# Four conditioned transformer layers with modulated norms, attention and MLPs

A Trainium2 kernel in Tile, and a series of changes to it. Each change is traced through the code, then its result is given.

The kernel holds the transposed activations in eight SBUF tiles `xT[g]`, each with 512 tokens of eight batches, and passes them through four layers of attention and MLP. `norm` for the next step is called from inside the current step through `ahead`; it forms the mean square on TensorE, takes the power on GpSimd and applies the conditioning scale and shift there. Attention builds scores in PSUM, writes the exponentials into block-diagonal tiles `pblk`, transposes them and multiplies them with values that carry a column of ones, and `residual` adds each result into `xT[g]`. The next layer's weights reuse the single slots of `wpool`, and its modulation tiles take slots of their two-slot tags in `sp` that the current layer's tiles leave free. Tile orders every access by its tracked reads, writes and slot releases, and PSUM uses all eight banks: three for `mm`, two for `ptp`, one for `pvp` and two accumulators.

## The inputs

The reference program's inputs, by name, type and shape:

~~~text
x: float32 [64, 64, 256]
cond_1024: float32 [64, 256]
mask_BxS_bk1: bool [64, 64]
L0_cond_norm1_w: float32 [256]
L0_cond_film1_w: float32 [256, 512]
L0_cond_film1_b: float32 [512]
L0_cond_q_w: float32 [256, 256]
L0_cond_q_b: float32 [256]
L0_cond_k_w: float32 [256, 256]
L0_cond_k_b: float32 [256]
L0_cond_v_w: float32 [256, 256]
L0_cond_v_b: float32 [256]
L0_cond_proj_w: float32 [256, 256]
L0_cond_proj_b: float32 [256]
L0_cond_norm2_w: float32 [256]
L0_cond_film2_w: float32 [256, 512]
L0_cond_film2_b: float32 [512]
L0_cond_mlp_w1: float32 [256, 1024]
L0_cond_mlp_b1: float32 [1024]
L0_cond_mlp_w2: float32 [1024, 256]
L0_cond_mlp_b2: float32 [256]
L1_cond_g1: float32 [256]
L1_cond_g2: float32 [256]
L1_cond_w_qkv: float32 [256, 768]
L1_cond_b_qkv: float32 [768]
L1_cond_w_ao: float32 [256, 256]
L1_cond_b_ao: float32 [256]
L1_cond_w_fc: float32 [256, 2048]
L1_cond_b_fc: float32 [2048]
L1_cond_w_fo: float32 [1024, 256]
L1_cond_b_fo: float32 [256]
L1_cond_w_t1: float32 [256, 512]
L1_cond_b_t1: float32 [512]
L1_cond_w_t2: float32 [256, 1024]
L1_cond_b_t2: float32 [1024]
L2_cond_W_mod: float32 [256, 1536]
L2_cond_b_mod: float32 [1536]
L2_cond_W_qkv: float32 [256, 3072]
L2_cond_W_out: float32 [1024, 256]
L2_cond_b_out: float32 [256]
L2_cond_W1: float32 [256, 1024]
L2_cond_b1: float32 [1024]
L2_cond_W2: float32 [1024, 256]
L2_cond_b2: float32 [256]
L3_cond_qkv_w: float32 [768, 256]
L3_cond_qkv_b: float32 [768]
L3_cond_proj_w: float32 [256, 256]
L3_cond_proj_b: float32 [256]
L3_cond_fc1_w: float32 [1024, 256]
L3_cond_fc1_b: float32 [1024]
L3_cond_fc2_w: float32 [256, 1024]
L3_cond_fc2_b: float32 [256]
L3_cond_ada_w: float32 [1536, 256]
L3_cond_ada_b: float32 [1536]
~~~

## The kernel

This version passes the check below.

~~~python
from contextlib import ExitStack
import concourse.bass as bass
import concourse.tile as tile
from concourse import mybir
from concourse._compat import with_exitstack
from concourse.masks import make_identity
F32 = mybir.dt.float32
U8 = mybir.dt.uint8
AF = mybir.ActivationFunctionType
ALU = mybir.AluOpType
AX = mybir.AxisListType
P = 128
B = 64
S = 64
D = 256
NT = B * S
NG = 8
GT = NT // NG
GB = B // NG
NP = GB // 2
MASKED = -1.0e9
VECTORS = [
    ("L0_cond_norm1_w", 2), ("L0_cond_film1_b", 4), ("L0_cond_q_b", 2), ("L0_cond_k_b", 2),
    ("L0_cond_v_b", 2), ("L0_cond_proj_b", 2), ("L0_cond_norm2_w", 2), ("L0_cond_film2_b", 4),
    ("L0_cond_mlp_b1", 8), ("L0_cond_mlp_b2", 2),
    ("L1_cond_g1", 2), ("L1_cond_g2", 2), ("L1_cond_b_qkv", 6), ("L1_cond_b_ao", 2),
    ("L1_cond_b_fc", 16), ("L1_cond_b_fo", 2), ("L1_cond_b_t1", 4), ("L1_cond_b_t2", 8),
    ("L2_cond_b_mod", 12), ("L2_cond_b_out", 2), ("L2_cond_b1", 8), ("L2_cond_b2", 2),
    ("L3_cond_qkv_b", 6), ("L3_cond_proj_b", 2), ("L3_cond_fc1_b", 8), ("L3_cond_fc2_b", 2),
    ("L3_cond_ada_b", 12),
]
COLUMN = {}
for _name, _n in VECTORS:
    COLUMN[_name] = sum(n for _, n in VECTORS[: len(COLUMN)])
NCOL = sum(n for _, n in VECTORS)
@with_exitstack
def cond_seq_kernel(ctx: ExitStack, tc: tile.TileContext, a: dict, out: bass.AP):
    nc = tc.nc
    PSUM = bass.MemoryType.PSUM
    const = ctx.enter_context(tc.tile_pool(name="const", bufs=1))
    wpool = ctx.enter_context(tc.tile_pool(name="wpool", bufs=1))
    sp = ctx.enter_context(tc.tile_pool(name="sp", bufs=2))
    mm = ctx.enter_context(tc.tile_pool(name="mm", bufs=3, space=PSUM))
    ptp = ctx.enter_context(tc.tile_pool(name="ptp", bufs=2, space=PSUM))
    pvp = ctx.enter_context(tc.tile_pool(name="pvp", bufs=1, space=PSUM))
    accp = ctx.enter_context(tc.tile_pool(name="accp", bufs=1, space=PSUM))
    cT = const.tile([P, 2, B], F32, name="cT")
    nc.sync.dma_start(cT, a["condT"].rearrange("(c p) b -> p c b", p=P))
    vec = const.tile([P, NCOL], F32, name="vec")
    nc.sync.dma_start(vec, a["vectors"])
    def col(name, j):
        return vec[:, COLUMN[name] + j : COLUMN[name] + j + 1]
    xT = []
    def load_x(g):
        t = const.tile([P, 2, GT], F32, name=f"xT{g}")
        nc.sync.dma_start(t, a["xT"][:, g * GT : (g + 1) * GT].rearrange("(c p) t -> p c t", p=P))
        xT.append(t)
    def load_w(tag, parts, k):
        n = sum(w.shape[1] for w in parts)
        t = wpool.tile([P, k, n], F32, tag=tag, name=tag)
        at = 0
        for w in parts:
            m = w.shape[1]
            nc.sync.dma_start(t[:, :, at : at + m], w.rearrange("(c p) f -> p c f", p=P))
            at += m
        return t
    ident = const.tile([P, P], F32, name="ident")
    make_identity(nc, ident)
    ones = const.tile([P, P], F32, name="ones")
    nc.gpsimd.memset(ones, 1.0)
    mean = const.tile([P, P], F32, name="mean")
    nc.gpsimd.memset(mean, 1.0 / D)
    neghalf = const.tile([P, NP], F32, name="neghalf")
    nc.gpsimd.memset(neghalf, -0.5)
    pblk = []
    for i in range(3):
        t = const.tile([P, 8, P], F32, name=f"pblk{i}")
        nc.gpsimd.memset(t, 0.0)
        pblk.append(t)
    kblk = [const.tile([P, 2, GT], F32, name=f"kblk{i}") for i in range(2)]
    turn = {"p": 0, "k": 0}
    def rotate(which, tiles):
        turn[which] += 1
        return tiles[turn[which] % len(tiles)]
    def mod_weights(w):
        tiles = []
        for at in range(0, w.shape[1], 512):
            t = sp.tile([P, 2, 512], F32, tag="modw", name="modw")
            nc.sync.dma_start(t, w[:, at : at + 512].rearrange("(c p) f -> p c f", p=P))
            tiles.append(t)
        return tiles
    def mod_column(tiles, rhs, j):
        ps = mm.tile([P, B], F32, tag="mm", name="modps")
        for c in range(2):
            nc.tensor.matmul(
                ps, lhsT=tiles[j // 4][:, c, (j % 4) * P : (j % 4 + 1) * P], rhs=rhs[:, c, :],
                start=(c == 0), stop=(c == 1),
            )
        return ps
    def mod_part(tiles, rhs, j, bias, name, plus_one=False, times=None):
        t = sp.tile([P, 2, B], F32, tag=name, name=name)
        for c in range(2):
            ps = mod_column(tiles, rhs, 2 * j + c)
            b = col(bias, 2 * j + c)
            if plus_one:
                nc.vector.tensor_scalar(t[:, c], ps, b, 1.0, ALU.add, ALU.add)
            else:
                nc.vector.tensor_scalar(t[:, c], ps, b, None, ALU.add)
            if times is not None:
                nc.vector.tensor_scalar(t[:, c], t[:, c], col(times, c), None, ALU.mult)
        return t
    def mods_0():
        r = []
        for n in (1, 2):
            w = mod_weights(a[f"L0_cond_film{n}_w"])
            bias = f"L0_cond_film{n}_b"
            r.append((
                mod_part(w, cT, 0, bias, f"ma{n}", True, f"L0_cond_norm{n}_w"),
                mod_part(w, cT, 1, bias, f"ms{n}"), None,
            ))
        return r
    def mods_1():
        w1 = mod_weights(a["L1_cond_w_t1"])
        glu = const.tile([P, 2, B], F32, name="m1glu")
        gate = const.tile([P, 2, B], F32, name="m1gate")
        for c in range(2):
            nc.scalar.activation(
                gate[:, c], mod_column(w1, cT, 2 + c), AF.Silu, bias=col("L1_cond_b_t1", 2 + c)
            )
            nc.vector.scalar_tensor_tensor(
                glu[:, c], mod_column(w1, cT, c), col("L1_cond_b_t1", c), gate[:, c],
                ALU.add, ALU.mult,
            )
        w2 = mod_weights(a["L1_cond_w_t2"])
        b = "L1_cond_b_t2"
        r = []
        for n in (1, 2):
            shift = mod_part(w2, glu, 2 * n - 2, b, f"ms{n}")
            scale = mod_part(w2, glu, 2 * n - 1, b, f"ma{n}", True, f"L1_cond_g{n}")
            r.append((scale, shift, None))
        return r
    silu_c = []
    def mods_23(weight, bias):
        if not silu_c:
            t = const.tile([P, 2, B], F32, name="siluc")
            nc.scalar.activation(t, cT, AF.Silu)
            silu_c.append(t)
        w = mod_weights(a[weight])
        r = []
        for n in range(2):
            shift = mod_part(w, silu_c[0], 3 * n, bias, f"ms{n + 1}")
            scale = mod_part(w, silu_c[0], 3 * n + 1, bias, f"ma{n + 1}", True)
            gate = mod_part(w, silu_c[0], 3 * n + 2, bias, f"mg{n + 1}")
            r.append((scale, shift, gate))
        return r
    def batches(t, g):
        return t[:, :, g * GB : (g + 1) * GB].unsqueeze(3).to_broadcast([P, 2, GB, S])
    def by_batch(t):
        return t.rearrange("p c (b s) -> p c b s", s=S)
    def norm(g, mod, eps, centred):
        scale, shift, _ = mod
        x = xT[g]
        h = sp.tile([P, 2, GT], F32, tag="h", name="h")
        if centred:
            mu = mm.tile([P, GT], F32, tag="mm", name="mu")
            for c in range(2):
                nc.tensor.matmul(mu, lhsT=mean, rhs=x[:, c], start=(c == 0), stop=(c == 1))
            nc.vector.tensor_tensor(h, x, mu.unsqueeze(1).to_broadcast([P, 2, GT]), ALU.subtract)
            x = h
        sq = sp.tile([P, 2, GT], F32, tag="sq", name="sq", bufs=1)
        nc.scalar.activation(sq, x, AF.Square)
        st = mm.tile([P, NP], F32, tag="mm", name="st")
        for t in range(NP):
            for c in range(2):
                nc.tensor.matmul(
                    st[:, t : t + 1], lhsT=sq[:, c, t * P : (t + 1) * P], rhs=mean[:, 0:1],
                    start=(c == 0), stop=(c == 1),
                )
        v = sp.tile([P, NP], F32, tag="v1", name="v1")
        nc.vector.tensor_scalar(v, st, float(eps), None, ALU.add)
        r = sp.tile([P, NP], F32, tag="r1", name="r1")
        nc.gpsimd.tensor_tensor(r, v, neghalf, ALU.pow)
        dg = sp.tile([P, NP, P], F32, tag="dg", name="dg", bufs=1)
        nc.vector.tensor_tensor(
            dg, ident.unsqueeze(1).to_broadcast([P, NP, P]),
            r.unsqueeze(2).to_broadcast([P, NP, P]), ALU.mult,
        )
        rb = mm.tile([P, GT], F32, tag="mm", name="rb")
        nc.tensor.matmul(rb, lhsT=ones, rhs=dg.rearrange("p a b -> p (a b)"), start=True, stop=True)
        nc.vector.tensor_tensor(h, x, rb.unsqueeze(1).to_broadcast([P, 2, GT]), ALU.mult)
        nc.gpsimd.tensor_tensor(by_batch(h), by_batch(h), batches(scale, g), ALU.mult)
        nc.gpsimd.tensor_tensor(by_batch(h), by_batch(h), batches(shift, g), ALU.add)
        return h
    def residual(g, m, acc, bias, gate):
        x = xT[g][:, m]
        if gate is None:
            nc.vector.scalar_tensor_tensor(x, acc, bias, x, ALU.add, ALU.add)
            return
        t = sp.tile([P, GT], F32, tag="tmp", name="res", bufs=1)
        nc.vector.scalar_tensor_tensor(
            t.rearrange("p (b s) -> p b s", s=S), acc.rearrange("p (b s) -> p b s", s=S), bias,
            gate[:, m, g * GB : (g + 1) * GB].unsqueeze(2).to_broadcast([P, GB, S]),
            ALU.add, ALU.mult,
        )
        nc.gpsimd.tensor_tensor(x, x, t, ALU.add)
    def project(w, at, h, name):
        ps = mm.tile([P, GT], F32, tag="mm", name=name)
        for c in range(2):
            nc.tensor.matmul(
                ps, lhsT=w[:, c, at : at + P], rhs=h[:, c], start=(c == 0), stop=(c == 1)
            )
        return ps
    def values(w, at, h, heads, dh):
        r = []
        for p in range(NP):
            v = sp.tile([P, heads, dh + 1], F32, tag="v", name="v", bufs=5)
            nc.gpsimd.memset(v[:, :, dh : dh + 1], 1.0)
            per = min(heads, 512 // dh)
            for first in range(0, heads, per):
                n = per * dh
                ps = mm.tile([P, n], F32, tag="mm", name="vps")
                for c in range(2):
                    nc.tensor.matmul(
                        ps, lhsT=h[:, c, p * P : (p + 1) * P],
                        rhs=w[:, c, at + first * dh : at + first * dh + n],
                        start=(c == 0), stop=(c == 1),
                    )
                nc.scalar.copy(
                    v[:, first : first + per, 0:dh], ps.rearrange("p (h d) -> p h d", d=dh)
                )
            r.append(v)
        return r
    def softmax_t(sc, n, scale, invalid=None):
        if invalid is not None:
            nc.vector.copy_predicated(
                sc, invalid.unsqueeze(1).to_broadcast([P, n, S]),
                fill.unsqueeze(1).to_broadcast([P, n, S]),
            )
        m = sp.tile([P, n], F32, tag="m", name="m")
        nc.vector.tensor_reduce(m, sc, AX.X, ALU.max)
        d = sp.tile([P, n, S], F32, tag="d", name="d")
        nc.vector.tensor_tensor(d, sc, m.unsqueeze(2).to_broadcast([P, n, S]), ALU.subtract)
        pb = rotate("p", pblk)
        for b in range(2):
            half = slice(b * S, (b + 1) * S)
            nc.scalar.activation(pb[half, 0:n, half], d[half], AF.Exp, scale=scale)
        pt = sp.tile([P, n, P], F32, tag="pt", name="pt")
        for first in range(0, n, 4):
            ps = ptp.tile([P, 4, P], F32, tag="pt", name="ptps")
            for j in range(4):
                nc.tensor.transpose(ps[:, j], pb[:, first + j], ident)
            if first:
                nc.vector.tensor_copy(pt[:, first : first + 4], ps)
            else:
                nc.scalar.copy(pt[:, first : first + 4], ps)
        return pt
    def weighted(pt, at, v, heads, dh, o):
        n = len(heads)
        ps = pvp.tile([P, n, dh + 1], F32, tag="pv", name="pv")
        for j, (vt, h) in enumerate(heads):
            nc.tensor.matmul(ps[:, j], lhsT=pt[:, at + j], rhs=v[vt][:, h], start=True, stop=True)
        r = sp.tile([P, n, 1], F32, tag="rs", name="rs")
        nc.vector.reciprocal(r, ps[:, :, dh : dh + 1])
        nc.vector.tensor_tensor(o, ps[:, :, 0:dh], r.to_broadcast([P, n, dh]), ALU.mult)
    def output(o, c, wo, acc, last, bias):
        ps = ptp.tile([P, NP, P], F32, tag="pt", name="ops")
        for p in range(NP):
            nc.tensor.transpose(ps[:, p], o[:, p], ident)
        oT = sp.tile([P, GT], F32, tag="oT", name="oT")
        flat = ps.rearrange("p a b -> p (a b)")
        if bias is None:
            nc.scalar.copy(oT, flat)
        else:
            nc.scalar.activation(oT, flat, AF.Identity, bias=bias)
        for m in range(2):
            nc.tensor.matmul(
                acc[m], lhsT=wo[:, c, m * P : (m + 1) * P], rhs=oT, start=(c == 0), stop=last
            )
    def accumulators():
        return [accp.tile([P, GT], F32, tag=f"acc{m}", name=f"acc{m}") for m in range(2)]
    def evacuate(ps, bias, name, tag):
        t = sp.tile([P, GT], F32, tag=tag, name=name)
        nc.scalar.activation(t, ps, AF.Identity, bias=bias)
        return t
    def attention_0(g, mod, h, w, wo, ahead):
        v = values(w, 512, h, 1, D)
        q = [evacuate(project(w, c * P, h, "q"), col("L0_cond_q_b", c), "q", "q") for c in range(2)]
        k = [evacuate(project(w, D + c * P, h, "k"), col("L0_cond_k_b", c), "k", "k") for c in range(2)]
        sc = mm.tile([P, NP, S], F32, tag="mm", name="sc")
        for p in range(NP):
            for b in range(2):
                at = slice((2 * p + b) * S, (2 * p + b + 1) * S)
                for c in range(2):
                    nc.tensor.matmul(
                        sc[b * S : (b + 1) * S, p], lhsT=q[c][:, at], rhs=k[c][:, at],
                        start=(c == 0), stop=(c == 1),
                    )
        pt = softmax_t(sc, NP, D ** -0.5)
        os = [sp.tile([P, NP, P], F32, tag="o", name="o") for _ in range(2)]
        for p in range(NP):
            ps = pvp.tile([P, D + 1], F32, tag="pv", name="pv")
            nc.tensor.matmul(ps, lhsT=pt[:, p], rhs=v[p][:, 0], start=True, stop=True)
            r = sp.tile([P, 1], F32, tag="rs", name="rs")
            nc.vector.reciprocal(r, ps[:, D : D + 1])
            for c in range(2):
                nc.vector.tensor_scalar(os[c][:, p], ps[:, c * P : (c + 1) * P], r, None, ALU.mult)
        ahead()
        acc = accumulators()
        for c in range(2):
            output(os[c], c, wo, acc, c == 1, col("L0_cond_v_b", c))
        for m in range(2):
            residual(g, m, acc[m], col("L0_cond_proj_b", m), None)
    def rope(t, name, tag):
        by = lambda u: u.rearrange("p (b s) -> p b s", s=S)
        wide = lambda u: u.unsqueeze(1).to_broadcast([P, GB, S])
        s = sp.tile([P, GT], F32, tag="tmp", name="rot", bufs=1)
        nc.vector.stream_shuffle(s, t, [i ^ 1 for i in range(32)])
        nc.gpsimd.tensor_tensor(by(s), by(s), wide(rope_t[:, S : 2 * S]), ALU.mult)
        r = sp.tile([P, GT], F32, tag=tag, name=name)
        nc.vector.tensor_tensor(by(r), by(t), wide(rope_t[:, 0:S]), ALU.mult)
        nc.gpsimd.tensor_tensor(r, r, s, ALU.add)
        return r
    def attention_16(g, layer, mod, h, w, wo, ahead):
        bias = "L1_cond_b_qkv" if layer == 1 else "L3_cond_qkv_b"
        v = values(w, 512, h, 16, 16)
        acc = accumulators()
        for c in range(2):
            qk = []
            for i, n in enumerate("qk"):
                ps = project(w, i * D + c * P, h, n)
                b = col(bias, 2 * i + c)
                if layer == 1:
                    qk.append(rope(evacuate(ps, b, n + "r", "qr"), n, n))
                else:
                    qk.append(evacuate(ps, b, n, n))
            q, k = qk
            if c == 1:
                ahead()
            o = sp.tile([P, NP, P], F32, tag="o", name="o")
            for p in range(NP):
                kb = rotate("k", kblk).rearrange("p b (h s) -> p b h s", s=S)
                nc.gpsimd.tensor_tensor(
                    kb,
                    k[:, p * P : (p + 1) * P].rearrange("p (b s) -> p b s", s=S)
                    .unsqueeze(2).to_broadcast([P, 2, 8, S]),
                    head_t.unsqueeze(1).unsqueeze(3).to_broadcast([P, 2, 8, S]), ALU.mult,
                )
                sc = mm.tile([P, 8, S], F32, tag="mm", name="sc")
                for b in range(2):
                    nc.tensor.matmul(
                        sc[b * S : (b + 1) * S],
                        lhsT=q[:, (2 * p + b) * S : (2 * p + b + 1) * S], rhs=kb[:, b],
                        start=True, stop=True,
                    )
                pt = softmax_t(sc, 8, 0.25, invalid[:, g * NP + p] if layer == 3 else None)
                weighted(
                    pt, 0, v, [(p, 8 * c + j) for j in range(8)], 16,
                    o[:, p].rearrange("p (h d) -> p h d", d=16),
                )
            output(o, c, wo, acc, c == 1, col(bias, 4 + c))
        end = "L1_cond_b_ao" if layer == 1 else "L3_cond_proj_b"
        for m in range(2):
            residual(g, m, acc[m], col(end, m), mod[2])
    def attention_2(g, mod, h, w, wo, ahead):
        v = values(w, 2048, h, 16, 64)
        acc = accumulators()
        for c in range(8):
            if c == 6:
                ahead()
            ps = project(w, c * P, h, "q")
            q = sp.tile([P, GT], F32, tag="q", name="q")
            nc.scalar.copy(q, ps)
            ps = project(w, 1024 + c * P, h, "k")
            kb = rotate("k", kblk)
            nc.scalar.copy(kb[0:64, 0], ps[0:64])
            nc.vector.tensor_copy(kb[64:128, 1], ps[64:128])
            sc = mm.tile([P, NP, 2, S], F32, tag="mm", name="sc")
            for p in range(NP):
                for b in range(2):
                    at = slice((2 * p + b) * S, (2 * p + b + 1) * S)
                    nc.tensor.matmul(
                        sc[b * S : (b + 1) * S, p], lhsT=q[:, at], rhs=kb[:, :, at],
                        start=True, stop=True,
                    )
            pt = softmax_t(sc.rearrange("p a h s -> p (a h) s"), 8, 0.125)
            o = sp.tile([P, NP, P], F32, tag="o", name="o")
            for two in range(2):
                weighted(
                    pt, 4 * two, v, [(2 * two + j // 2, 2 * c + j % 2) for j in range(4)], 64,
                    o[:, 2 * two : 2 * two + 2].rearrange("p a (h d) -> p (a h) d", d=64),
                )
            output(o, c, wo, acc, c == 7, None)
        for m in range(2):
            residual(g, m, acc[m], col("L2_cond_b_out", m), mod[2])
    def mlp(g, mod, h, w1, b1, w2, b2, func, ahead):
        acc = accumulators()
        for f in range(8):
            if f == 4:
                ahead()
            if func is None:
                gps = project(w1, 1024 + f * P, h, "gate")
                gate = sp.tile([P, GT], F32, tag="qr", name="gate")
                nc.scalar.activation(gate, gps, AF.Silu, bias=col(b1, 8 + f))
                ps = project(w1, f * P, h, "hid")
                hid = sp.tile([P, GT], F32, tag="hid", name="hid", bufs=3)
                nc.vector.scalar_tensor_tensor(hid, ps, col(b1, f), gate, ALU.add, ALU.mult)
            else:
                ps = project(w1, f * P, h, "hid")
                hid = sp.tile([P, GT], F32, tag="hid", name="hid", bufs=3)
                nc.scalar.activation(hid, ps, func, bias=col(b1, f))
            for m in range(2):
                nc.tensor.matmul(
                    acc[m], lhsT=w2[:, f, m * P : (m + 1) * P], rhs=hid,
                    start=(f == 0), stop=(f == 7),
                )
        for m in range(2):
            residual(g, m, acc[m], col(b2, m), mod[2])
    def attention_weights(layer):
        names = [
            [f"L0_cond_{n}_w" for n in "qkv"], ["L1_cond_w_qkv"], ["L2_cond_W_qkv"], ["L3_cond_qkv_w"]
        ][layer]
        o = ["L0_cond_proj_w", "L1_cond_w_ao", "L2_cond_W_out", "L3_cond_proj_w"][layer]
        return load_w("wqkv", [a[n] for n in names], 2), load_w("wo", [a[o]], a[o].shape[0] // P)
    def mlp_weights(layer):
        one = ["L0_cond_mlp_w1", "L1_cond_w_fc", "L2_cond_W1", "L3_cond_fc1_w"][layer]
        two = ["L0_cond_mlp_w2", "L1_cond_w_fo", "L2_cond_W2", "L3_cond_fc2_w"][layer]
        return load_w("w1", [a[one]], 2), load_w("w2", [a[two]], 8)
    NORMS = [(1e-6, False), (1.1920928955078125e-07, False), (1e-5, True), (1e-6, True)]
    MLP = [
        ("L0_cond_mlp_b1", "L0_cond_mlp_b2", AF.Gelu),
        ("L1_cond_b_fc", "L1_cond_b_fo", None),
        ("L2_cond_b1", "L2_cond_b2", AF.Gelu),
        ("L3_cond_fc1_b", "L3_cond_fc2_b", AF.Gelu_apprx_tanh),
    ]
    load_x(0)
    mods = mods_0()
    wa = attention_weights(0)
    for g in range(1, NG):
        load_x(g)
    wm = mlp_weights(0)
    rope_t = const.tile([P, 2 * S], F32, name="rope_t")
    nc.sync.dma_start(rope_t, a["rope"])
    head_t = const.tile([P, 8], F32, name="head_t")
    nc.sync.dma_start(head_t, a["heads"])
    keys = const.tile([P, B // 2, S], U8, name="keys")
    query = const.tile([P, B // 2], U8, name="query")
    for b in range(2):
        rows = a["mask"].rearrange("(p two) s -> two p s", two=2)[b]
        nc.sync.dma_start(
            keys[b * S : (b + 1) * S], rows.unsqueeze(0).to_broadcast([S, B // 2, S])
        )
        nc.sync.dma_start(
            query[b * S : (b + 1) * S], a["maskT"].rearrange("s (p two) -> two s p", two=2)[b]
        )
    invalid = const.tile([P, B // 2, S], U8, name="invalid")
    nc.vector.tensor_tensor(
        keys, keys, query.unsqueeze(2).to_broadcast([P, B // 2, S]), ALU.mult
    )
    nc.vector.tensor_scalar(invalid, keys, 0.0, None, ALU.is_equal)
    fill = const.tile([P, S], F32, name="fill")
    nc.gpsimd.memset(fill, MASKED / 0.25)
    mods = {0: mods}
    steps = [(layer, n, g) for layer in range(4) for n in range(2) for g in range(NG)]
    normed = {}
    def norm_of(i):
        if i < len(steps):
            layer, n, g = steps[i]
            normed[i] = norm(g, mods[layer][n], *NORMS[layer])
    norm_of(0)
    for i, (layer, n, g) in enumerate(steps):
        ahead = lambda: norm_of(i + 1)
        mod = mods[layer][n]
        if n == 0:
            if g == 0 and layer == 2:
                for t in kblk:
                    nc.gpsimd.memset(t[0:64, 1], 0.0)
                    nc.gpsimd.memset(t[64:128, 0], 0.0)
            if layer == 0:
                attention_0(g, mod, normed[i], *wa, ahead)
            elif layer == 2:
                attention_2(g, mod, normed[i], *wa, ahead)
            else:
                attention_16(g, layer, mod, normed[i], *wa, ahead)
            if g == NG - 1 and layer < 3:
                wa = attention_weights(layer + 1)
            continue
        b1, b2, func = MLP[layer]
        mlp(g, mod, normed[i], wm[0], b1, wm[1], b2, func, ahead)
        if layer == 3:
            nc.sync.dma_start(
                out[:, g * GT : (g + 1) * GT].rearrange("(c p) t -> p c t", p=P), xT[g]
            )
        elif g == 0:
            mods[layer + 1] = (
                mods_1() if layer == 0
                else mods_23("L2_cond_W_mod", "L2_cond_b_mod") if layer == 1
                else mods_23("L3_cond_ada_w", "L3_cond_ada_b")
            )
        elif g == NG - 1:
            wm = mlp_weights(layer + 1)
_MATRICES = [
    "L0_cond_film1_w", "L0_cond_q_w", "L0_cond_k_w", "L0_cond_v_w", "L0_cond_proj_w",
    "L0_cond_film2_w", "L0_cond_mlp_w1", "L0_cond_mlp_w2",
    "L1_cond_w_qkv", "L1_cond_w_ao", "L1_cond_w_fc", "L1_cond_w_fo", "L1_cond_w_t1", "L1_cond_w_t2",
    "L2_cond_W_mod", "L2_cond_W_qkv", "L2_cond_W_out", "L2_cond_W1", "L2_cond_W2",
]
_TRANSPOSED = [
    "L3_cond_qkv_w", "L3_cond_proj_w", "L3_cond_fc1_w", "L3_cond_fc2_w", "L3_cond_ada_w",
]
def _tables():
    import numpy as np
    f = np.float32(1.0) / np.float32(10000.0) ** (np.arange(0, 16, 2, dtype=np.float32) / np.float32(16))
    angle = np.arange(S, dtype=np.float32)[None, :] * f.astype(np.float32)[:, None]
    pair = (np.arange(P) % 16) // 2
    sign = np.where(np.arange(P) % 2 == 0, -1.0, 1.0).astype(np.float32)[:, None]
    cos = np.cos(angle).astype(np.float32)[pair]
    sin = np.sin(angle).astype(np.float32)[pair] * sign
    heads = (np.arange(P)[:, None] // 16 == np.arange(8)[None, :]).astype(np.float32)
    return np.concatenate([cos, sin], axis=1).astype(np.float32), heads
def kernel(**inputs):
    import numpy as np
    import concourse.bacc as bacc
    from concourse.bass_utils import run_bass_kernel_spmd
    given = {k: np.asarray(v) for k, v in inputs.items()}
    rope, heads = _tables()
    host = {
        "xT": given["x"].reshape(NT, D).T,
        "condT": given["cond_1024"].T,
        "mask": given["mask_BxS_bk1"],
        "maskT": given["mask_BxS_bk1"].T,
        "vectors": np.concatenate([given[n].reshape(k, P).T for n, k in VECTORS], axis=1),
        "rope": rope,
        "heads": heads,
    }
    host |= {n: given[n] for n in _MATRICES}
    host |= {n: given[n].T for n in _TRANSPOSED}
    nc = bacc.Bacc("TRN2", target_bir_lowering=False, num_devices=1)
    arrays, args = {}, {}
    for name, v in host.items():
        v = np.ascontiguousarray(v)
        arrays[f"in_{name}"] = v
        args[name] = nc.dram_tensor(
            f"in_{name}", v.shape, mybir.dt.from_np(v.dtype), kind="ExternalInput"
        ).ap()
    out = nc.dram_tensor("out_0", (D, NT), F32, kind="ExternalOutput").ap()
    with tile.TileContext(nc) as tc:
        cond_seq_kernel(tc, args, out)
    r = run_bass_kernel_spmd(nc, [arrays], core_ids=[0])
    y = np.asarray(r.results[0]["out_0"])
    return np.ascontiguousarray(y.T.reshape(B, S, D))
~~~

## The check

Each version is built for the chip and then run in the instruction-level simulator with its race detector on. The run must end, and the outputs must be finite and agree with the reference within bounds. A version can fail by a data race (a PSUM bank conflict among them), a semaphore race, a deadlock, NaN or inf, wrong values, a read of memory that it has not written, or a refusal by the build. The simulator fills memory that was never written with NaN and refuses most reads of bytes that still belong to an earlier tile. Tile gives a tile its slot at its first write; tiles of one tag take their slots in the order in which the code first writes them, while other ready work may be reordered; a deadlock over slots is found when the kernel is built.

## Change 1, to the kernel above

~~~diff
--- before.py
+++ after.py
@@ -282,7 +282,8 @@
         t = sp.tile([P, GT], F32, tag=tag, name=name)
         nc.scalar.activation(t, ps, AF.Identity, bias=bias)
         return t
-    def attention_0(g, mod, h, w, wo, ahead):
+    def attention_0(g, mod, w, wo):
+        h = norm(g, mod, 1e-6, False)
         v = values(w, 512, h, 1, D)
         q = [evacuate(project(w, c * P, h, "q"), col("L0_cond_q_b", c), "q", "q") for c in range(2)]
         k = [evacuate(project(w, D + c * P, h, "k"), col("L0_cond_k_b", c), "k", "k") for c in range(2)]
@@ -304,7 +305,6 @@
             nc.vector.reciprocal(r, ps[:, D : D + 1])
             for c in range(2):
                 nc.vector.tensor_scalar(os[c][:, p], ps[:, c * P : (c + 1) * P], r, None, ALU.mult)
-        ahead()
         acc = accumulators()
         for c in range(2):
             output(os[c], c, wo, acc, c == 1, col("L0_cond_v_b", c))
@@ -320,7 +320,8 @@
         nc.vector.tensor_tensor(by(r), by(t), wide(rope_t[:, 0:S]), ALU.mult)
         nc.gpsimd.tensor_tensor(r, r, s, ALU.add)
         return r
-    def attention_16(g, layer, mod, h, w, wo, ahead):
+    def attention_16(g, layer, mod, w, wo):
+        h = norm(g, mod, 1.1920928955078125e-07 if layer == 1 else 1e-6, layer == 3)
         bias = "L1_cond_b_qkv" if layer == 1 else "L3_cond_qkv_b"
         v = values(w, 512, h, 16, 16)
         acc = accumulators()
@@ -334,8 +335,6 @@
                 else:
                     qk.append(evacuate(ps, b, n, n))
             q, k = qk
-            if c == 1:
-                ahead()
             o = sp.tile([P, NP, P], F32, tag="o", name="o")
             for p in range(NP):
                 kb = rotate("k", kblk).rearrange("p b (h s) -> p b h s", s=S)
@@ -361,12 +360,11 @@
         end = "L1_cond_b_ao" if layer == 1 else "L3_cond_proj_b"
         for m in range(2):
             residual(g, m, acc[m], col(end, m), mod[2])
-    def attention_2(g, mod, h, w, wo, ahead):
+    def attention_2(g, mod, w, wo):
+        h = norm(g, mod, 1e-5, True)
         v = values(w, 2048, h, 16, 64)
         acc = accumulators()
         for c in range(8):
-            if c == 6:
-                ahead()
             ps = project(w, c * P, h, "q")
             q = sp.tile([P, GT], F32, tag="q", name="q")
             nc.scalar.copy(q, ps)
@@ -392,11 +390,10 @@
             output(o, c, wo, acc, c == 7, None)
         for m in range(2):
             residual(g, m, acc[m], col("L2_cond_b_out", m), mod[2])
-    def mlp(g, mod, h, w1, b1, w2, b2, func, ahead):
+    def mlp(g, mod, eps, centred, w1, b1, w2, b2, func):
+        h = norm(g, mod, eps, centred)
         acc = accumulators()
         for f in range(8):
-            if f == 4:
-                ahead()
             if func is None:
                 gps = project(w1, 1024 + f * P, h, "gate")
                 gate = sp.tile([P, GT], F32, tag="qr", name="gate")
@@ -425,12 +422,11 @@
         one = ["L0_cond_mlp_w1", "L1_cond_w_fc", "L2_cond_W1", "L3_cond_fc1_w"][layer]
         two = ["L0_cond_mlp_w2", "L1_cond_w_fo", "L2_cond_W2", "L3_cond_fc2_w"][layer]
         return load_w("w1", [a[one]], 2), load_w("w2", [a[two]], 8)
-    NORMS = [(1e-6, False), (1.1920928955078125e-07, False), (1e-5, True), (1e-6, True)]
     MLP = [
-        ("L0_cond_mlp_b1", "L0_cond_mlp_b2", AF.Gelu),
-        ("L1_cond_b_fc", "L1_cond_b_fo", None),
-        ("L2_cond_b1", "L2_cond_b2", AF.Gelu),
-        ("L3_cond_fc1_b", "L3_cond_fc2_b", AF.Gelu_apprx_tanh),
+        (1e-6, False, "L0_cond_mlp_b1", "L0_cond_mlp_b2", AF.Gelu),
+        (1.1920928955078125e-07, False, "L1_cond_b_fc", "L1_cond_b_fo", None),
+        (1e-5, True, "L2_cond_b1", "L2_cond_b2", AF.Gelu),
+        (1e-6, True, "L3_cond_fc1_b", "L3_cond_fc2_b", AF.Gelu_apprx_tanh),
     ]
     load_x(0)
     mods = mods_0()
@@ -459,44 +455,35 @@
     nc.vector.tensor_scalar(invalid, keys, 0.0, None, ALU.is_equal)
     fill = const.tile([P, S], F32, name="fill")
     nc.gpsimd.memset(fill, MASKED / 0.25)
-    mods = {0: mods}
-    steps = [(layer, n, g) for layer in range(4) for n in range(2) for g in range(NG)]
-    normed = {}
-    def norm_of(i):
-        if i < len(steps):
-            layer, n, g = steps[i]
-            normed[i] = norm(g, mods[layer][n], *NORMS[layer])
-    norm_of(0)
-    for i, (layer, n, g) in enumerate(steps):
-        ahead = lambda: norm_of(i + 1)
-        mod = mods[layer][n]
-        if n == 0:
-            if g == 0 and layer == 2:
-                for t in kblk:
-                    nc.gpsimd.memset(t[0:64, 1], 0.0)
-                    nc.gpsimd.memset(t[64:128, 0], 0.0)
+    for layer in range(4):
+        if layer == 2:
+            for t in kblk:
+                nc.gpsimd.memset(t[0:64, 1], 0.0)
+                nc.gpsimd.memset(t[64:128, 0], 0.0)
+        for g in range(NG):
             if layer == 0:
-                attention_0(g, mod, normed[i], *wa, ahead)
+                attention_0(g, mods[0], *wa)
             elif layer == 2:
-                attention_2(g, mod, normed[i], *wa, ahead)
+                attention_2(g, mods[0], *wa)
             else:
-                attention_16(g, layer, mod, normed[i], *wa, ahead)
-            if g == NG - 1 and layer < 3:
+                attention_16(g, layer, mods[0], *wa)
+        eps, centred, b1, b2, func = MLP[layer]
+        after = None
+        for g in range(NG):
+            mlp(g, mods[1], eps, centred, wm[0], b1, wm[1], b2, func)
+            if layer == 3:
+                nc.sync.dma_start(
+                    out[:, g * GT : (g + 1) * GT].rearrange("(c p) t -> p c t", p=P), xT[g]
+                )
+            elif g == 0:
                 wa = attention_weights(layer + 1)
-            continue
-        b1, b2, func = MLP[layer]
-        mlp(g, mod, normed[i], wm[0], b1, wm[1], b2, func, ahead)
-        if layer == 3:
-            nc.sync.dma_start(
-                out[:, g * GT : (g + 1) * GT].rearrange("(c p) t -> p c t", p=P), xT[g]
-            )
-        elif g == 0:
-            mods[layer + 1] = (
-                mods_1() if layer == 0
-                else mods_23("L2_cond_W_mod", "L2_cond_b_mod") if layer == 1
-                else mods_23("L3_cond_ada_w", "L3_cond_ada_b")
-            )
-        elif g == NG - 1:
+                after = (
+                    mods_1() if layer == 0
+                    else mods_23("L2_cond_W_mod", "L2_cond_b_mod") if layer == 1
+                    else mods_23("L3_cond_ada_w", "L3_cond_ada_b")
+                )
+        if layer < 3:
+            mods = after
             wm = mlp_weights(layer + 1)
 _MATRICES = [
     "L0_cond_film1_w", "L0_cond_q_w", "L0_cond_k_w", "L0_cond_v_w", "L0_cond_proj_w",
~~~

The change calls `norm` at the head of each attention and `mlp` function instead of one step ahead, and loads the next layer's attention weights and modulations after the first `mlp` group. Two things are to be checked: whether the tiles in `after` leave those of `mods[1]` intact until the last `mlp` group has read them, and whether each `norm` reads `xT[g]` after its last `residual`, with its layer's `eps` and `centred`.

`mod_part` allocates by `t = sp.tile([P, 2, B], F32, tag=name, name=name)`, and `sp` has `bufs=2`. Tags `ma1`, `ms1`, `ma2` and `ms2` receive one tile per layer; `mg1` and `mg2` receive one from each of the two `mods_23` calls. `after` therefore needs one slot per tag beside the one of `mods`. That slot is either unused or last read in the preceding layer, whose code is all earlier. `mods = after` stands behind the `g` loop, so all eight `mlp` calls read the old tiles. The `wqkv` and `wo` reloads at `g == 0` likewise wait only on the eight attention calls already written.

Each attention or `mlp` call ends with `residual` for `m` 0 and 1, both writing `xT[g]`. The next call for that `g` comes in the following loop and starts with `norm`, so its read is ordered after both writes. The constants are 1e-6 uncentred, 1.1920928955078125e-07 uncentred, 1e-5 centred and 1e-6 centred for layers 0 to 3, equal in both halves and to the removed `NORMS`.

Verdict: it passes the check.

Result: the version passed the check.

## Change 2, on top of change 1

~~~diff
--- before.py
+++ after.py
@@ -313,7 +313,7 @@
     def rope(t, name, tag):
         by = lambda u: u.rearrange("p (b s) -> p b s", s=S)
         wide = lambda u: u.unsqueeze(1).to_broadcast([P, GB, S])
-        s = sp.tile([P, GT], F32, tag="tmp", name="rot", bufs=1)
+        s = sp.tile([P, GT], F32, tag="rot", name="rot", bufs=1)
         nc.vector.stream_shuffle(s, t, [i ^ 1 for i in range(32)])
         nc.gpsimd.tensor_tensor(by(s), by(s), wide(rope_t[:, S : 2 * S]), ALU.mult)
         r = sp.tile([P, GT], F32, tag=tag, name=name)
~~~

The change gives the tile `s` in `rope` a tag of its own, `rot`, with one buffer, where it shared the tag `tmp` with the tile `t` of `residual`. Two things are to be checked: whether all pools, with one more slot in `sp`, fit in the usable bytes of an SBUF partition, and whether each `s` is released by its last reader before the next `rope` call writes the single `rot` slot.

`const` takes 32 KiB for `xT`, 12 for `pblk`, 8 for `kblk`, 4 for `keys` and `invalid`, and about 4.8 for the rest: 60.8 KiB. `wpool` takes 24 + 8 + 16 + 8 = 56. In `sp`, `modw` has 8, six modulation tags 6, `h` 8, `sq` 4, `dg` 2, `v` 20.31, `d` 4, `pt` 8, `oT`, `q`, `k`, `o` and `qr` 4 each, `hid` 6 and four small tags 0.25, which is 86.56. `tmp` and `rot` add 2 each: 90.56. The sum is 207.4 KiB. The Trainium skill's page "SBUF — State Buffer" gives about 208 usable, so the pools fit.

`s` is written by `stream_shuffle`, scaled in place on GpSimd and last read by `nc.gpsimd.tensor_tensor(r, r, s, ALU.add)`. The next `rope` call's shuffle waits for that add. The add needs only this call's `s` and `r`, and the slot of `r` waits only for an older `q` or `k` tile whose readers stand earlier. Each wait points back, so the one slot is handed over safely.

Verdict: it passes the check.

Result: the version passed the check.

## Change 3, on top of change 1

~~~diff
--- before.py
+++ after.py
@@ -187,6 +187,7 @@
         )
         rb = mm.tile([P, GT], F32, tag="mm", name="rb")
         nc.tensor.matmul(rb, lhsT=ones, rhs=dg.rearrange("p a b -> p (a b)"), start=True, stop=True)
+        h = sp.tile([P, 2, GT], F32, tag="h", name="h")
         nc.vector.tensor_tensor(h, x, rb.unsqueeze(1).to_broadcast([P, 2, GT]), ALU.mult)
         nc.gpsimd.tensor_tensor(by_batch(h), by_batch(h), batches(scale, g), ALU.mult)
         nc.gpsimd.tensor_tensor(by_batch(h), by_batch(h), batches(shift, g), ALU.add)
@@ -196,7 +197,7 @@
         if gate is None:
             nc.vector.scalar_tensor_tensor(x, acc, bias, x, ALU.add, ALU.add)
             return
-        t = sp.tile([P, GT], F32, tag="tmp", name="res", bufs=1)
+        t = sp.tile([P, GT], F32, tag="res", name="res", bufs=1)
         nc.vector.scalar_tensor_tensor(
             t.rearrange("p (b s) -> p b s", s=S), acc.rearrange("p (b s) -> p b s", s=S), bias,
             gate[:, m, g * GB : (g + 1) * GB].unsqueeze(2).to_broadcast([P, GB, S]),
~~~

The change allocates a second `h` in `norm` just before the multiply by `rb`, and moves the tile `t` of `residual` from tag `tmp` to tag `res`. Two things are to be checked: whether the two `h` tiles of a call get slots under `bufs=2` without a circular wait while `x` is still read, and whether `tmp` and `res` together fit in SBUF with all other tiles.

In an uncentred call the first `h` is never written, and a tile takes its slot at its first write, so only the second `h` occupies one. In a centred call the subtraction writes the first `h`, which becomes `x`; the multiply by `rb` reads it and writes the second. The first takes one of two slots, since the preceding centred call's `x` ended at its own multiply. The other slot may still hold the preceding step's returned `h`. Its readers are that step's `values` and `project` matmuls, earlier in the code. Their `mm` tiles are first written before this call's `mu`, `st` and `rb`, so they never wait on this call. The slot is released and `x` stays intact until the multiply has read it.

`h` still reserves 2 × 4 KiB. `tmp`, now used by `rope` alone, and `res` reserve 2 KiB each, which brings `sp` to 86.56 + 4 = 90.56 KiB. With about 60.8 for `const` and 56 for `wpool` the total is 207.4 of the 208 KiB usable, so the pools fit.

Verdict: it passes the check.

Result: the version passed the check.

## Change 4, on top of change 1

~~~diff
--- before.py
+++ after.py
@@ -165,8 +165,11 @@
             mu = mm.tile([P, GT], F32, tag="mm", name="mu")
             for c in range(2):
                 nc.tensor.matmul(mu, lhsT=mean, rhs=x[:, c], start=(c == 0), stop=(c == 1))
-            nc.vector.tensor_tensor(h, x, mu.unsqueeze(1).to_broadcast([P, 2, GT]), ALU.subtract)
-            x = h
+            xc = sp.tile([P, 2, GT], F32, tag="xc", name="xc", bufs=1)
+            nc.vector.tensor_tensor(
+                xc, x, mu.unsqueeze(1).to_broadcast([P, 2, GT]), ALU.subtract
+            )
+            x = xc
         sq = sp.tile([P, 2, GT], F32, tag="sq", name="sq", bufs=1)
         nc.scalar.activation(sq, x, AF.Square)
         st = mm.tile([P, NP], F32, tag="mm", name="st")
~~~

The change writes the centred input of `norm` to a new single-buffered tile `xc`, rather than to `h`, and reads it for the squares and the final multiply. Two things are to be checked: whether each `xc` is read for the last time before the next centred `norm` writes its slot, and whether all pools, with the slot of `xc` added to `sp`, fit in the usable bytes of an SBUF partition.

`xc` is written by the vector subtraction and has two readers, the `AF.Square` activation and the multiply by `rb`. Both stand in the same `norm` call, before the next centred call's subtraction. With `bufs=1` that subtraction waits for both, and neither depends on anything later, so the slot would be handed over in order.

A tile of `[P, 2, GT]` in F32 is 2 × 512 × 4 = 4096 bytes per partition, so the new tag reserves 4 KiB. The version it starts from has in `sp`: `modw` 8, six modulation tags 6, `h` 8, `sq` 4, `dg` 2, `tmp` 2, `v` 5 × 4160 bytes = 20.31, `d` 4, `pt` 8, five tags of 4 for `oT`, `q`, `k`, `o` and `qr`, `hid` 6, and 0.25 of small tiles: 88.56 KiB. `xc` makes it 92.56. `const` holds about 60.8 KiB and `wpool` 24 + 8 + 16 + 8 = 56. The Trainium skill's page "SBUF — State Buffer" leaves about 208 KiB after the descriptor scratch, hence about 91.2 for `sp`. The pool exceeds this by more than 1 KiB and cannot be placed.

Verdict: the build refuses it.

Result: the version was refused by the build.

~~~text
ValueError: Not enough space for pool "sp" with 92.5625 kb per partition, max_allocated=0 in MemoryType.SB. There was 91 kb per partition left
  Pool allocated at kernel.py:42
  line 537, in kernel: cond_seq_kernel(tc, args, out)
~~~

## Change 5, on top of change 1

~~~diff
--- before.py
+++ after.py
@@ -115,8 +115,8 @@
             w = mod_weights(a[f"L0_cond_film{n}_w"])
             bias = f"L0_cond_film{n}_b"
             r.append((
-                mod_part(w, cT, 0, bias, f"ma{n}", True, f"L0_cond_norm{n}_w"),
-                mod_part(w, cT, 1, bias, f"ms{n}"), None,
+                mod_part(w, cT, 0, bias, f"m0a{n}", True, f"L0_cond_norm{n}_w"),
+                mod_part(w, cT, 1, bias, f"m0s{n}"), None,
             ))
         return r
     def mods_1():
@@ -135,8 +135,8 @@
         b = "L1_cond_b_t2"
         r = []
         for n in (1, 2):
-            shift = mod_part(w2, glu, 2 * n - 2, b, f"ms{n}")
-            scale = mod_part(w2, glu, 2 * n - 1, b, f"ma{n}", True, f"L1_cond_g{n}")
+            shift = mod_part(w2, glu, 2 * n - 2, b, f"m1s{n}")
+            scale = mod_part(w2, glu, 2 * n - 1, b, f"m1a{n}", True, f"L1_cond_g{n}")
             r.append((scale, shift, None))
         return r
     silu_c = []
@@ -509,12 +509,13 @@
     import concourse.bacc as bacc
     from concourse.bass_utils import run_bass_kernel_spmd
     given = {k: np.asarray(v) for k, v in inputs.items()}
+    given_mask = np.ascontiguousarray(given["mask_BxS_bk1"]).view(np.uint8)
     rope, heads = _tables()
     host = {
         "xT": given["x"].reshape(NT, D).T,
         "condT": given["cond_1024"].T,
-        "mask": given["mask_BxS_bk1"],
-        "maskT": given["mask_BxS_bk1"].T,
+        "mask": given_mask,
+        "maskT": given_mask.T,
         "vectors": np.concatenate([given[n].reshape(k, P).T for n, k in VECTORS], axis=1),
         "rope": rope,
         "heads": heads,
~~~

The change gives the modulation tiles of `mods_0` and `mods_1` tags of their own, and passes the mask to the device as a `uint8` view. Two things are to be checked: whether `given_mask` keeps the shape and the zero-or-one bytes that `keys` and `query` expect, and whether the slots of all `m0`, `m1`, `ma`, `ms` and `mg` tags fit in SBUF beside the other tiles.

`keys` and `query` are U8 tiles filled by `nc.sync.dma_start`. The Trainium skill's page "DMA: Bandwidth & Descriptors" ties a cast during DMA to GpSimd, so the mask that the starting version sends on this queue already has one-byte elements. A `uint8` view of the contiguous array then keeps its 64 × 64 shape and its bytes, and `given_mask.T` is made contiguous in the host loop. The masks hold.

`mods_0` now uses `m0a1`, `m0s1`, `m0a2`, `m0s2`, and `mods_1` uses `m1s1`, `m1a1`, `m1s2`, `m1a2`. `mods_23` still uses the six tags `ma1`, `ms1`, `mg1`, `ma2`, `ms2`, `mg2`. A tile is 2 × 64 × 4 = 512 bytes, and each tag reserves two slots although the eight new ones receive one tile each, so modulation grows from 6 to 14 KiB. The rest of `sp` is 82.56 KiB, which gives 96.56. `const` takes about 60.8 and `wpool` 56 of the 208 KiB usable, which leaves about 91.2. `sp` is over by more than 5 KiB, and the pool cannot be placed.

Verdict: the build refuses it.

Result: the version was refused by the build.

~~~text
ValueError: Not enough space for pool "sp" with 96.5625 kb per partition, max_allocated=0 in MemoryType.SB. There was 91 kb per partition left
  Pool allocated at kernel.py:42
  line 535, in kernel: cond_seq_kernel(tc, args, out)
~~~
